# A change to a kernel

A Trainium2 kernel in Tile. Each change is traced through the code before it is run; then its result is given, and at the end why.

## The inputs

From the reference program:

~~~python
kernel_name = 'mk_adaln_d1_jaxref_r8_43ea11'
~~~

The reference program's inputs, by name, type and shape:

~~~text
L0_attn_x: float32 [4, 512, 256]
L0_attn_wq: float32 [256, 256]
L0_attn_wk: float32 [256, 64]
L0_attn_wv: float32 [256, 64]
L0_attn_wo: float32 [256, 256]
L0_ffn_gate_w: float32 [16, 256]
L0_ffn_expert_up_w: float32 [16, 352, 256]
L0_ffn_expert_down_w: float32 [16, 256, 176]
L0_ffn_shared_up_w: float32 [704, 256]
L0_ffn_shared_down_w: float32 [256, 352]
L0_c: float32 [4, 256]
L0_wmod: float32 [256, 1536]
~~~

## The kernel

This version passes the check below.

~~~python
import math
from contextlib import ExitStack
import concourse.bass as bass
import concourse.tile as tile
from concourse import mybir
from concourse.bass import ts
from concourse.masks import make_identity
from concourse._compat import with_exitstack
F32 = mybir.dt.float32
BF16 = mybir.dt.bfloat16
AF = mybir.ActivationFunctionType
ALU = mybir.AluOpType
AX = mybir.AxisListType
PSUM = bass.MemoryType.PSUM
P = 128
B, S, D = 4, 512, 256
NT = S // P
KC = D // P
NG, REP, HD = 8, 4, 8
SLOTS = 3
NPK = 3
MROW = SLOTS * HD
VW = HD + 1
E, I, TOPG, TOPK = 16, 176, 2, 4
NGRP = 4
EG = E // NGRP
NEC = E * I // P
SI = 2 * I
SCH = [(0, 128), (128, 128), (256, SI - 256)]
LN_EPS = 1e-5
NEG = -3.0e38
@with_exitstack
def kernel_body(
    ctx: ExitStack,
    tc: tile.TileContext,
    x: bass.AP,
    wq: bass.AP,
    wk: bass.AP,
    wv: bass.AP,
    wo: bass.AP,
    gate_t: bass.AP,
    up_t: bass.AP,
    down_t: bass.AP,
    sup_t: bass.AP,
    sdown_t: bass.AP,
    c_t: bass.AP,
    wmod: bass.AP,
    out: bass.AP,
):
    nc = tc.nc
    qk_scale = 1.0 / math.sqrt(HD)
    const = ctx.enter_context(tc.tile_pool(name="const", bufs=1))
    x_sb = const.tile([P, B * NT, D], F32, name="x_sb")
    x_r = x.rearrange("(n p) d -> p n d", p=P)
    out_r = out.rearrange("(n p) d -> p n d", p=P)
    nc.sync.dma_start(out=x_sb[:, 0:NT, :], in_=x_r[:, 0:NT, :])
    ident = const.tile([P, P], F32, name="ident")
    make_identity(nc, ident)
    ident_h = const.tile([P, P], BF16, name="ident_h")
    nc.gpsimd.tensor_copy(ident_h, ident)
    seen = const.tile([P, P], BF16, name="seen")
    nc.gpsimd.memset(seen, 0.0)
    nc.gpsimd.affine_select(
        out=seen,
        in_=seen,
        pattern=[[-1, P]],
        base=0,
        channel_multiplier=1,
        compare_op=ALU.is_ge,
        fill=NEG,
    )
    kscale = const.tile([P, SLOTS], F32, name="kscale")
    kbias = const.tile([P, SLOTS], F32, name="kbias")
    krow = const.tile([P, SLOTS, REP], F32, name="krow")
    for t, rows, first, value in ((kscale, HD, 0, 1.0), (kbias, 1, MROW, -1.0)):
        nc.gpsimd.memset(krow, value)
        for sign, base in ((1, -first), (-1, first + rows - 1)):
            nc.gpsimd.affine_select(
                out=krow,
                in_=krow,
                pattern=[[-sign * rows, SLOTS], [-sign * 32, REP]],
                base=base,
                channel_multiplier=sign,
                compare_op=ALU.is_ge,
                fill=0.0,
            )
        nc.vector.tensor_reduce(t, krow, AX.X, ALU.add)
    mhalf = const.tile([P, NT], F32, name="mhalf")
    nc.gpsimd.memset(mhalf, -0.5)
    before = const.tile([P, E, E], F32, name="before")
    nc.gpsimd.memset(before, 1.0)
    nc.gpsimd.affine_select(
        out=before,
        in_=before,
        pattern=[[1, E], [-1, E]],
        base=0,
        channel_multiplier=0,
        compare_op=ALU.is_gt,
        fill=0.0,
    )
    sup_sb = const.tile([P, KC, 2 * SI], F32, name="sup_sb")
    sdown_sb = const.tile([P, len(SCH), D], F32, name="sdown_sb")
    gate_sb = const.tile([P, KC, E], F32, name="gate_sb")
    mod_t = const.tile([P, KC, 4, B], F32, name="mod_t")
    g_sb = const.tile([P, B, 2, D], F32, name="g_sb")
    h2t = const.tile([P, KC, B * S], F32, name="h2t")
    cwt = const.tile([E, B * S], F32, name="cwt")
    def attention():
        with ExitStack() as ectx:
            wts = ectx.enter_context(tc.tile_pool(name="wts", bufs=1))
            wq_sb = wts.tile([P, KC, NPK, P], F32, name="wq_sb")
            wk_sb = wts.tile([P, KC, NPK, P], F32, name="wk_sb")
            wv_sb = wts.tile([P, KC, NG * HD], F32, name="wv_sb")
            wo_sb = wts.tile([P, KC, D], F32, name="wo_sb")
            vaugs = [wts.tile([P, NT, NG, 32], F32, name=f"vaug{n}") for n in range(2)]
            mpads = [wts.tile([P, NT, P], F32, name=f"mpad{n}") for n in range(2)]
            with tc.tile_pool(name="setup", bufs=1) as sp, tc.tile_pool(
                name="setup_ps", bufs=2, space=PSUM
            ) as sps:
                ct = sp.tile([P, KC, B], F32, name="ct")
                nc.sync.dma_start(out=ct, in_=c_t.rearrange("(k p) b -> p k b", p=P))
                wmod_sb = sp.tile([P, KC, 6 * D], F32, name="wmod_sb")
                nc.sync.dma_start(out=wmod_sb, in_=wmod.rearrange("(k p) n -> p k n", p=P))
                nc.sync.dma_start(out=wq_sb, in_=wq.rearrange("(k p) n m -> p k n m", p=P))
                nc.sync.dma_start(out=wk_sb, in_=wk.rearrange("(k p) n m -> p k n m", p=P))
                nc.sync.dma_start(out=wv_sb, in_=wv.rearrange("(k p) n -> p k n", p=P))
                nc.sync.dma_start(out=wo_sb, in_=wo.rearrange("(k p) n -> p k n", p=P))
                for b in range(1, B):
                    nc.sync.dma_start(
                        out=x_sb[:, b * NT : (b + 1) * NT, :], in_=x_r[:, b * NT : (b + 1) * NT, :]
                    )
                nc.sync.dma_start(out=gate_sb, in_=gate_t.rearrange("(k p) n -> p k n", p=P))
                nc.sync.dma_start(out=sup_sb, in_=sup_t.rearrange("(k p) n -> p k n", p=P))
                for n, (r0, rows) in enumerate(SCH):
                    nc.sync.dma_start(out=sdown_sb[:rows, n, :], in_=sdown_t[r0 : r0 + rows, :])
                for t in vaugs:
                    nc.gpsimd.memset(t, 0.0)
                    for g in range(NG):
                        one = VW * (g % SLOTS) + HD
                        nc.gpsimd.memset(t[:, :, g, one : one + 1], 1.0)
                for t in mpads:
                    nc.gpsimd.memset(t, 0.0)
                sct = sp.tile([P, KC, B], F32, name="sct")
                nc.scalar.activation(sct, ct, AF.Silu)
                scb = sp.tile([P, KC, B, P], F32, name="scb")
                nc.vector.tensor_copy(scb, sct.unsqueeze(3).to_broadcast([P, KC, B, P]))
                pm = sps.tile([P, KC, 4, B], F32, name="pm")
                for n in range(KC):
                    for w, part in enumerate((0, 1, 3, 4)):
                        for k in range(KC):
                            nc.tensor.matmul(
                                pm[:, n, w, :],
                                lhsT=wmod_sb[:, k, part * D + n * P : part * D + (n + 1) * P],
                                rhs=sct[:, k, :],
                                start=(k == 0),
                                stop=(k == KC - 1),
                            )
                nc.vector.tensor_copy(mod_t, pm)
                for w in (1, 3):
                    nc.vector.tensor_scalar_add(mod_t[:, :, w, :], mod_t[:, :, w, :], 1.0)
                for b in range(B):
                    pg = sps.tile([P, 2, D], F32, name="pg")
                    for w, part in enumerate((2, 5)):
                        for k in range(KC):
                            nc.tensor.matmul(
                                pg[:, w, :],
                                lhsT=scb[:, k, b, :],
                                rhs=wmod_sb[:, k, part * D : (part + 1) * D],
                                start=(k == 0),
                                stop=(k == KC - 1),
                            )
                    sign = sp.tile([P, 2, D], F32, name="sign", bufs=2)
                    nc.vector.tensor_scalar(sign, pg, 0.0, 2.0, ALU.is_ge, ALU.mult)
                    nc.vector.tensor_scalar_add(sign, sign, -1.0)
                    mag = sp.tile([P, 2, D], F32, name="mag", bufs=2)
                    nc.vector.tensor_tensor(mag, pg, sign, ALU.mult)
                    nc.vector.scalar_tensor_tensor(
                        g_sb[:, b], mag, 0.25, sign, ALU.max, ALU.mult
                    )
            work = ectx.enter_context(tc.tile_pool(name="work", bufs=2))
            ps2 = ectx.enter_context(tc.tile_pool(name="ps2", bufs=2, space=PSUM))
            psr = ectx.enter_context(tc.tile_pool(name="psr", bufs=2, space=PSUM))
            ps1 = ectx.enter_context(tc.tile_pool(name="ps1", bufs=1, space=PSUM))
            psa = ectx.enter_context(tc.tile_pool(name="psa", bufs=1, space=PSUM))
            def layernorm(b, which, dst):
                st = {}
                def stats():
                    s = work.tile([P, NT, 6], F32, name="bn")
                    mv = work.tile([P, NT, 2], F32, name="mv")
                    for i in range(NT):
                        nc.vector.bn_stats(s[:, i, :], x_sb[:, b * NT + i, :])
                        nc.vector.bn_aggr(mv[:, i, :], s[:, i, :])
                    ve = work.tile([P, NT], F32, name="ve")
                    nc.vector.tensor_scalar_add(ve, mv[:, :, 1], LN_EPS)
                    rs = work.tile([P, NT], F32, name="rs")
                    nc.gpsimd.tensor_tensor(rs, ve, mhalf, ALU.pow)
                    st.update(mv=mv, rs=rs)
                def normalize():
                    xn = work.tile([P, NT, D], F32, name="xn")
                    for i in range(NT):
                        nc.vector.tensor_scalar(
                            xn[:, i, :],
                            x_sb[:, b * NT + i, :],
                            st["mv"][:, i, 0:1],
                            st["rs"][:, i : i + 1],
                            ALU.subtract,
                            ALU.mult,
                        )
                    st["xn"] = xn
                def turn(k):
                    pt = ps1.tile([P, S], F32, name="p1")
                    for i in range(NT):
                        nc.tensor.transpose(pt[:, ts(i, P)], st["xn"][:, i, ts(k, P)], ident)
                    nc.scalar.activation(
                        dst(k),
                        pt,
                        AF.Identity,
                        bias=mod_t[:, k, 2 * which, b : b + 1],
                        scale=mod_t[:, k, 2 * which + 1, b : b + 1],
                    )
                return [stats, normalize, *[lambda k=k: turn(k) for k in range(KC)]]
            ht = {}
            def norm1(b):
                def begin():
                    ht[b] = work.tile([P, KC, S], F32, name="ht")
                steps = layernorm(b, 0, lambda k: ht[b][:, k, :])
                return [begin, *steps, lambda: project_v(b)]
            def project_v(b):
                pv = ps1.tile([P, NT, NG * HD], F32, name="p1")
                for i in range(NT):
                    for k in range(KC):
                        nc.tensor.matmul(
                            pv[:, i, :],
                            lhsT=ht[b][:, k, ts(i, P)],
                            rhs=wv_sb[:, k, :],
                            start=(k == 0),
                            stop=(k == KC - 1),
                        )
                pv = pv.rearrange("p i (g d) -> p i g d", d=HD)
                for j in range(SLOTS):
                    nc.scalar.copy(
                        vaugs[b % 2][:, :, j::SLOTS, VW * j : VW * j + HD], pv[:, :, j::SLOTS, :]
                    )
            qt, kt, qs, ys = {}, {}, {}, {}
            def slots(s):
                return range(min(SLOTS, NG - SLOTS * (s % NPK)))
            def project_q(s):
                b, n = divmod(s, NPK)
                pq = ps1.tile([P, S], F32, name="p1")
                for k in range(KC):
                    nc.tensor.matmul(
                        pq,
                        lhsT=wq_sb[:, k, n, :],
                        rhs=ht[b][:, k, :],
                        start=(k == 0),
                        stop=(k == KC - 1),
                    )
                qt[s] = work.tile([P, S], F32, name="qt", bufs=3)
                nc.scalar.copy(qt[s], pq)
            def project_k(s):
                b, n = divmod(s, NPK)
                pk = ps1.tile([P, S], F32, name="p1")
                for k in range(KC):
                    nc.tensor.matmul(
                        pk,
                        lhsT=wk_sb[:, k, n, :],
                        rhs=ht[b][:, k, :],
                        start=(k == 0),
                        stop=(k == KC - 1),
                    )
                for j in slots(s):
                    kt[s, j] = work.tile([P, S], F32, name="kt", bufs=8)
                    nc.scalar.activation(
                        kt[s, j],
                        pk,
                        AF.Identity,
                        bias=kbias[:, j : j + 1],
                        scale=kscale[:, j : j + 1],
                    )
            def row_max(s, j, i, r):
                w = (i + 1) * P
                q0 = 32 * r
                pr = psr.tile([P, S], F32, name="pr")
                nc.tensor.matmul(
                    pr[:, :w],
                    lhsT=qt[s][q0 : q0 + 32, ts(i, P)],
                    rhs=kt[s, j][q0 : q0 + 32, :w],
                    start=True,
                    stop=False,
                )
                nc.tensor.matmul(
                    pr[:, w - P : w], lhsT=ident_h, rhs=seen, start=False, stop=True
                )
                col = q0 + MROW + j
                nc.vector.tensor_reduce(
                    mpads[s % 2][:, i, col : col + 1], pr[:, :w], AX.X, ALU.max
                )
            def shift(s):
                pt = ps1.tile([P, S], F32, name="p1")
                for i in range(NT):
                    nc.tensor.transpose(pt[:, ts(i, P)], mpads[s % 2][:, i, :], ident)
                qs[s] = work.tile([P, S], F32, name="qs")
                nc.vector.tensor_tensor(qs[s], pt, qt[s], ALU.add)
            def scores(s, j, c, pair):
                w = S - c * P
                pe = ps2.tile([P, 2, S], F32, name="p2")
                for n in range(2):
                    q0 = 32 * (2 * pair + n)
                    nc.tensor.matmul(
                        pe[:, n, :w],
                        lhsT=kt[s, j][q0 : q0 + 32, ts(c, P)],
                        rhs=qs[s][q0 : q0 + 32, c * P :],
                        start=True,
                        stop=True,
                    )
                ex = work.tile([P, 2, S], F32, name="ex", bufs=6)
                nc.scalar.activation(ex[:, :, :w], pe[:, :, :w], AF.Exp, scale=qk_scale)
                nc.gpsimd.affine_select(
                    out=ex[:, :, 0:P],
                    in_=ex[:, :, 0:P],
                    pattern=[[0, 2], [1, P]],
                    base=0,
                    channel_multiplier=-1,
                    compare_op=ALU.is_ge,
                    fill=0.0,
                )
                return ex
            def weigh(s, j, c, exs, pa):
                b, n = divmod(s, NPK)
                w = S - c * P
                last = slots(s)[-1]
                for r in range(REP):
                    nc.tensor.matmul(
                        pa[32 * r : 32 * r + 32, c * P :],
                        lhsT=vaugs[b % 2][:, c, SLOTS * n + j, :],
                        rhs=exs[r // 2][:, r % 2, :w],
                        start=(j == 0 and c == 0),
                        stop=(j == last and c == NT - 1),
                        skip_group_check=True,
                    )
            def finish(s, pa):
                b, n = divmod(s, NPK)
                m = len(slots(s))
                st = {}
                def evacuate():
                    yr = work.tile([P, S], F32, name="yr")
                    nc.scalar.copy(yr, pa)
                    st["yr"] = yr
                def divide():
                    pt = ps1.tile([P, NT, P], F32, name="p1")
                    for i in range(NT):
                        nc.tensor.transpose(pt[:, i, :], st["yr"][:, ts(i, P)], ident)
                    pv = pt.rearrange("p i (r d) -> p i r d", d=32)[:, :, :, 0 : m * VW]
                    pv = pv.rearrange("p i r (j d) -> p i r j d", d=VW)
                    rc = work.tile([P, NT, REP, m], F32, name="rc")
                    nc.vector.reciprocal(rc, pv[:, :, :, :, HD])
                    if n == 0:
                        ys[b] = work.tile([P, NT, D], F32, name="y")
                    c0 = n * REP * SLOTS * HD
                    yv = ys[b][:, :, c0 : c0 + REP * m * HD]
                    yv = yv.rearrange("p i (r j d) -> p i r j d", r=REP, d=HD)
                    for i in range(NT):
                        nc.vector.tensor_tensor(
                            yv[:, i],
                            pv[:, i, :, :, 0:HD],
                            rc[:, i].unsqueeze(3).to_broadcast([P, REP, m, HD]),
                            ALU.mult,
                        )
                return evacuate, divide
            def after(b):
                st = {}
                def turn(k):
                    if k == 0:
                        st["yt"] = work.tile([P, KC, S], F32, name="yt", bufs=1)
                    pt = ps1.tile([P, S], F32, name="p1")
                    for i in range(NT):
                        nc.tensor.transpose(pt[:, ts(i, P)], ys[b][:, i, ts(k, P)], ident)
                    nc.scalar.copy(st["yt"][:, k, :], pt)
                def project(half):
                    po = ps1.tile([P, 2, D], F32, name="p1")
                    for j in range(2):
                        for k in range(KC):
                            nc.tensor.matmul(
                                po[:, j, :],
                                lhsT=st["yt"][:, k, ts(2 * half + j, P)],
                                rhs=wo_sb[:, k, :],
                                start=(k == 0),
                                stop=(k == KC - 1),
                            )
                    ao = work.tile([P, 2, D], F32, name="ao")
                    nc.vector.tensor_tensor(
                        ao, po, g_sb[:, b, 0:1, :].to_broadcast([P, 2, D]), ALU.mult
                    )
                    xs = x_sb[:, b * NT + 2 * half : b * NT + 2 * half + 2, :]
                    nc.gpsimd.tensor_tensor(xs, xs, ao, ALU.add)
                return [
                    *[lambda k=k: turn(k) for k in range(KC)],
                    *[lambda h=h: project(h) for h in range(NT // 2)],
                    *layernorm(b, 1, lambda k: h2t[:, k, ts(b, S)]),
                    *gating(b),
                ]
            def rank(vals, n, m, tag):
                vi = vals.unsqueeze(3).to_broadcast([P, n, m, m])
                vj = vals.unsqueeze(2).to_broadcast([P, n, m, m])
                gt = work.tile([P, n, m, m], F32, name=f"gt{tag}", bufs=1)
                nc.vector.tensor_tensor(gt, vj, vi, ALU.is_gt)
                eq = work.tile([P, n, m, m], F32, name=f"eq{tag}", bufs=1)
                nc.vector.tensor_tensor(eq, vj, vi, ALU.is_equal)
                nc.vector.tensor_tensor(
                    eq, eq, before[:, 0:m, 0:m].unsqueeze(1).to_broadcast([P, n, m, m]), ALU.mult
                )
                nc.vector.tensor_tensor(gt, gt, eq, ALU.add)
                rk = work.tile([P, n, m], F32, name=f"rk{tag}")
                nc.vector.tensor_reduce(rk, gt, AX.X, ALU.add)
                return rk
            def gating(b):
                st = {}
                def softmax():
                    pl = ps1.tile([P, NT, E], F32, name="p1")
                    for i in range(NT):
                        for k in range(KC):
                            nc.tensor.matmul(
                                pl[:, i, :],
                                lhsT=h2t[:, k, b * S + i * P : b * S + (i + 1) * P],
                                rhs=gate_sb[:, k, :],
                                start=(k == 0),
                                stop=(k == KC - 1),
                            )
                    mx = work.tile([P, NT], F32, name="mx")
                    nc.vector.tensor_reduce(mx, pl, AX.X, ALU.max)
                    sc = work.tile([P, NT, E], F32, name="sc")
                    nc.vector.tensor_tensor(
                        sc, pl, mx.unsqueeze(2).to_broadcast([P, NT, E]), ALU.subtract
                    )
                    nc.scalar.activation(sc, sc, AF.Exp)
                    sm = work.tile([P, NT], F32, name="sm")
                    nc.vector.tensor_reduce(sm, sc, AX.X, ALU.add)
                    nc.vector.reciprocal(sm, sm)
                    nc.vector.tensor_tensor(
                        sc, sc, sm.unsqueeze(2).to_broadcast([P, NT, E]), ALU.mult
                    )
                    st["sc"] = sc
                def groups():
                    sc = st["sc"].rearrange("p i (g e) -> p (i g) e", e=EG)
                    gs = work.tile([P, NT, NGRP], F32, name="gs")
                    nc.vector.tensor_reduce(gs.rearrange("p i g -> p (i g)"), sc, AX.X, ALU.max)
                    rk = rank(gs, NT, NGRP, "g")
                    nc.vector.tensor_scalar(rk, rk, float(TOPG), None, ALU.is_lt)
                    nc.vector.tensor_tensor(
                        sc,
                        sc,
                        rk.rearrange("p i g -> p (i g)")
                        .unsqueeze(2)
                        .to_broadcast([P, NT * NGRP, EG]),
                        ALU.mult,
                    )
                def experts():
                    sc = st["sc"]
                    rk = rank(sc, NT, E, "e")
                    cw = work.tile([P, NT, E], F32, name="cw")
                    nc.vector.scalar_tensor_tensor(cw, rk, float(TOPK), sc, ALU.is_lt, ALU.mult)
                    sm = work.tile([P, NT], F32, name="sm")
                    nc.vector.tensor_reduce(sm, cw, AX.X, ALU.add)
                    nc.vector.tensor_scalar_add(sm, sm, 1e-20)
                    nc.vector.reciprocal(sm, sm)
                    nc.vector.tensor_tensor(
                        cw, cw, sm.unsqueeze(2).to_broadcast([P, NT, E]), ALU.mult
                    )
                    st["cw"] = cw
                def turn():
                    pc = ps1.tile([P, S], F32, name="p1")
                    for i in range(NT):
                        nc.tensor.matmul(
                            pc[0:E, ts(i, P)],
                            lhsT=st["cw"][:, i, :],
                            rhs=ident,
                            start=True,
                            stop=True,
                        )
                    nc.scalar.copy(cwt[:, ts(b, S)], pc[0:E, :])
                return [softmax, groups, experts, turn]
            for step in norm1(0):
                step()
            for s in (0, 1):
                project_q(s)
                project_k(s)
            def maxes(s):
                return [(j, i, r) for j in slots(s) for i in range(NT) for r in range(REP)]
            for j, i, r in maxes(0):
                row_max(0, j, i, r)
            shift(0)
            ns = B * NPK
            post = []
            pend = []
            for s in range(ns):
                b, n = divmod(s, NPK)
                if n == 0 and b > 0:
                    pend += after(b - 1)
                if n == 0 and b + 1 < B:
                    pend += norm1(b + 1)
                pa = psa.tile([P, S], F32, name="pa")
                steps = [(j, c) for j in slots(s) for c in range(NT)]
                todo = maxes(s + 1) if s + 1 < ns else []
                total, done = len(todo), 0
                last = None
                for t, (j, c) in enumerate(steps):
                    upto = total * (t + 1) // len(steps)
                    mine, done = todo[done:upto], upto
                    half = len(mine) // 2
                    exs = [scores(s, j, c, 0)]
                    for m in mine[half:]:
                        row_max(s + 1, *m)
                    if last is not None:
                        weigh(s, *last, pa)
                    exs.append(scores(s, j, c, 1))
                    for m in mine[:half]:
                        row_max(s + 1, *m)
                    last = (j, c, exs)
                    if t == 0 and post:
                        post.pop()()
                    if s + 2 < ns and t == len(steps) - 5:
                        project_q(s + 2)
                    if s + 2 < ns and t == len(steps) - 3:
                        project_k(s + 2)
                    if t == len(steps) - 1 and s + 1 < ns:
                        shift(s + 1)
                    for step in pend[:1]:
                        pend.pop(0)()
                weigh(s, *last, pa)
                evacuate, divide = finish(s, pa)
                evacuate()
                post.append(divide)
            post.pop()()
            for step in pend + after(B - 1):
                step()
    attention()
    wp = ctx.enter_context(tc.tile_pool(name="ffn_w", bufs=1))
    fp = ctx.enter_context(tc.tile_pool(name="ffn", bufs=2))
    psf = ctx.enter_context(tc.tile_pool(name="psf", bufs=6, space=PSUM))
    pso = ctx.enter_context(tc.tile_pool(name="pso", bufs=2, space=PSUM))
    up_sb = []
    for n in range(NEC):
        t = wp.tile([P, KC, 2, P], F32, name=f"up{n}")
        nc.sync.dma_start(out=t, in_=up_t[n])
        up_sb.append(t)
    down_sb = wp.tile([P, NEC, D], F32, name="down_sb")
    down_r = down_t.rearrange("(n p) d -> p n d", p=P)
    half = NEC // 2
    nc.sync.dma_start(out=down_sb[:, :half, :], in_=down_r[:, :half, :])
    nc.sync.dma_start(out=down_sb[:, half:, :], in_=down_r[:, half:, :])
    ind = wp.tile([E, E * I], F32, name="ind")
    nc.gpsimd.memset(ind, 1.0)
    for base, sign in ((0, 1), (I - 1, -1)):
        nc.gpsimd.affine_select(
            out=ind,
            in_=ind,
            pattern=[[sign, E * I]],
            base=base,
            channel_multiplier=-sign * I,
            compare_op=ALU.is_ge,
            fill=0.0,
        )
    for b in range(B):
        hidden = []
        for n in range(len(SCH) + NEC):
            shared = n < len(SCH)
            if shared:
                r0, rows = SCH[n]
                wg = [sup_sb[:, k, r0 : r0 + rows] for k in range(KC)]
                wu = [sup_sb[:, k, SI + r0 : SI + r0 + rows] for k in range(KC)]
                wd = sdown_sb[:rows, n, :]
            else:
                e = n - len(SCH)
                rows = P
                wg = [up_sb[e][:, k, 0, :] for k in range(KC)]
                wu = [up_sb[e][:, k, 1, :] for k in range(KC)]
                wd = down_sb[:, e, :]
            pg = psf.tile([P, S], F32, name="pf")
            pu = psf.tile([P, S], F32, name="pf")
            for t, w in ((pg, wg), (pu, wu)):
                for k in range(KC):
                    nc.tensor.matmul(
                        t[:rows, :],
                        lhsT=w[k],
                        rhs=h2t[:, k, ts(b, S)],
                        start=(k == 0),
                        stop=(k == KC - 1),
                    )
            sg = fp.tile([P, S], F32, name="sg", bufs=3)
            nc.scalar.activation(sg[:rows, :], pg[:rows, :], AF.Silu)
            a = fp.tile([P, S], F32, name="a", bufs=len(SCH) + NEC + 1)
            nc.vector.tensor_tensor(a[:rows, :], sg[:rows, :], pu[:rows, :], ALU.mult)
            if not shared:
                pc = psf.tile([P, S], F32, name="pf")
                nc.tensor.matmul(
                    pc, lhsT=ind[:, ts(e, P)], rhs=cwt[:, ts(b, S)], start=True, stop=True
                )
                nc.vector.tensor_tensor(a, a, pc, ALU.mult)
            hidden.append((a, rows, wd))
        for i in range(NT):
            po = pso.tile([P, D], F32, name="po")
            for n, (a, rows, wd) in enumerate(hidden):
                nc.tensor.matmul(
                    po,
                    lhsT=a[:rows, ts(i, P)],
                    rhs=wd,
                    start=(n == 0),
                    stop=(n == len(hidden) - 1),
                )
            o = fp.tile([P, D], F32, name="o")
            nc.vector.tensor_tensor(o, po, g_sb[:, b, 1, :], ALU.mult)
            nc.gpsimd.tensor_tensor(o, o, x_sb[:, b * NT + i, :], ALU.add)
            nc.sync.dma_start(out=out_r[:, b * NT + i, :], in_=o)
def kernel(
    L0_attn_x,
    L0_attn_wq,
    L0_attn_wk,
    L0_attn_wv,
    L0_attn_wo,
    L0_ffn_gate_w,
    L0_ffn_expert_up_w,
    L0_ffn_expert_down_w,
    L0_ffn_shared_up_w,
    L0_ffn_shared_down_w,
    L0_c,
    L0_wmod,
):
    import numpy as np
    import concourse.bacc as bacc
    from concourse.bass_utils import run_bass_kernel_spmd
    up = np.asarray(L0_ffn_expert_up_w).reshape(E, 2, I, D).transpose(1, 0, 2, 3)
    up = up.reshape(2, NEC, P, KC, P)
    place = [(n, j, r) for n in range(NPK) for r in range(REP) for j in range(min(SLOTS, NG - SLOTS * n))]
    head = {x: (SLOTS * x[0] + x[1]) * REP + x[2] for x in place}
    wq = np.zeros((D, NPK, P), np.float32)
    wk = np.zeros((D, NPK, P), np.float32)
    for n, j, r in place:
        g = SLOTS * n + j
        c0 = 32 * r + HD * j
        h = head[n, j, r]
        wq[:, n, c0 : c0 + HD] = np.asarray(L0_attn_wq)[:, h * HD : (h + 1) * HD]
        wk[:, n, c0 : c0 + HD] = np.asarray(L0_attn_wk)[:, g * HD : (g + 1) * HD]
    wo = np.asarray(L0_attn_wo).reshape(NG * REP, HD, D)[[head[x] for x in place]]
    laid = {
        "x": np.asarray(L0_attn_x).reshape(B * S, D),
        "wq": wq,
        "wk": wk,
        "wv": np.asarray(L0_attn_wv),
        "wo": wo.reshape(D, D),
        "gate_t": np.asarray(L0_ffn_gate_w).T,
        "up_t": up.transpose(1, 4, 3, 0, 2),
        "down_t": np.asarray(L0_ffn_expert_down_w).transpose(0, 2, 1).reshape(E * I, D),
        "sup_t": np.asarray(L0_ffn_shared_up_w).T,
        "sdown_t": np.asarray(L0_ffn_shared_down_w).T,
        "c_t": np.asarray(L0_c).T,
        "wmod": np.asarray(L0_wmod),
    }
    nc = bacc.Bacc("TRN2", target_bir_lowering=False, num_devices=1)
    arrays, args = {}, []
    for name, a in laid.items():
        a = np.ascontiguousarray(a)
        arrays[f"in_{name}"] = a
        args.append(
            nc.dram_tensor(
                f"in_{name}", a.shape, mybir.dt.from_np(a.dtype), kind="ExternalInput"
            ).ap()
        )
    args.append(nc.dram_tensor("out_0", (B * S, D), F32, kind="ExternalOutput").ap())
    with tile.TileContext(nc) as tc:
        kernel_body(tc, *args)
    r = run_bass_kernel_spmd(nc, [arrays], core_ids=[0])
    return r.results[0]["out_0"].reshape(B, S, D)
~~~

## The check

Each version is built for the chip and then run in the instruction-level simulator with its race detector on. The run must end, and the outputs must be finite and agree with the reference within bounds. A version can fail by a data race, a semaphore race, a deadlock, NaN or inf, wrong values, a read of memory that it has not written, or a refusal by the build. The simulator fills memory that was never written with NaN and refuses most reads of bytes that still belong to an earlier tile. Tile gives a tile its slot at its first write; tiles of one tag take their slots in the order in which the code first writes them, while other ready work may be reordered; a deadlock over slots is found when the kernel is built.

## Change 1, to the kernel above

~~~diff
--- before.py
+++ after.py
@@ -19,7 +19,10 @@
 NG, REP, HD = 8, 4, 8
 SLOTS = 3
 NPK = 3
-MROW = SLOTS * HD
+PH = SLOTS * REP
+PT = 3
+QK = PT * PT * HD
+QKM = QK + PT
 VW = HD + 1
 E, I, TOPG, TOPK = 16, 176, 2, 4
 NGRP = 4
@@ -27,6 +30,7 @@
 NEC = E * I // P
 SI = 2 * I
 SCH = [(0, 128), (128, 128), (256, SI - 256)]
+CWR = 2 * 32 + E
 LN_EPS = 1e-5
 NEG = -3.0e38
 @with_exitstack
@@ -69,22 +73,6 @@
         compare_op=ALU.is_ge,
         fill=NEG,
     )
-    kscale = const.tile([P, SLOTS], F32, name="kscale")
-    kbias = const.tile([P, SLOTS], F32, name="kbias")
-    krow = const.tile([P, SLOTS, REP], F32, name="krow")
-    for t, rows, first, value in ((kscale, HD, 0, 1.0), (kbias, 1, MROW, -1.0)):
-        nc.gpsimd.memset(krow, value)
-        for sign, base in ((1, -first), (-1, first + rows - 1)):
-            nc.gpsimd.affine_select(
-                out=krow,
-                in_=krow,
-                pattern=[[-sign * rows, SLOTS], [-sign * 32, REP]],
-                base=base,
-                channel_multiplier=sign,
-                compare_op=ALU.is_ge,
-                fill=0.0,
-            )
-        nc.vector.tensor_reduce(t, krow, AX.X, ALU.add)
     mhalf = const.tile([P, NT], F32, name="mhalf")
     nc.gpsimd.memset(mhalf, -0.5)
     before = const.tile([P, E, E], F32, name="before")
@@ -104,16 +92,17 @@
     mod_t = const.tile([P, KC, 4, B], F32, name="mod_t")
     g_sb = const.tile([P, B, 2, D], F32, name="g_sb")
     h2t = const.tile([P, KC, B * S], F32, name="h2t")
-    cwt = const.tile([E, B * S], F32, name="cwt")
+    cwt = const.tile([CWR, B * S], BF16, name="cwt")
     def attention():
         with ExitStack() as ectx:
             wts = ectx.enter_context(tc.tile_pool(name="wts", bufs=1))
-            wq_sb = wts.tile([P, KC, NPK, P], F32, name="wq_sb")
-            wk_sb = wts.tile([P, KC, NPK, P], F32, name="wk_sb")
+            wq_sb = wts.tile([P, KC, D], F32, name="wq_sb")
+            wk_sb = wts.tile([P, KC, NG * HD], F32, name="wk_sb")
             wv_sb = wts.tile([P, KC, NG * HD], F32, name="wv_sb")
             wo_sb = wts.tile([P, KC, D], F32, name="wo_sb")
             vaugs = [wts.tile([P, NT, NG, 32], F32, name=f"vaug{n}") for n in range(2)]
-            mpads = [wts.tile([P, NT, P], F32, name=f"mpad{n}") for n in range(2)]
+            qx = [wts.tile([QKM, PH, S], BF16, name=f"qx{n}") for n in range(3)]
+            kx = [wts.tile([QKM, SLOTS, S], BF16, name=f"kx{n}") for n in range(3)]
             with tc.tile_pool(name="setup", bufs=1) as sp, tc.tile_pool(
                 name="setup_ps", bufs=2, space=PSUM
             ) as sps:
@@ -121,8 +110,8 @@
                 nc.sync.dma_start(out=ct, in_=c_t.rearrange("(k p) b -> p k b", p=P))
                 wmod_sb = sp.tile([P, KC, 6 * D], F32, name="wmod_sb")
                 nc.sync.dma_start(out=wmod_sb, in_=wmod.rearrange("(k p) n -> p k n", p=P))
-                nc.sync.dma_start(out=wq_sb, in_=wq.rearrange("(k p) n m -> p k n m", p=P))
-                nc.sync.dma_start(out=wk_sb, in_=wk.rearrange("(k p) n m -> p k n m", p=P))
+                nc.sync.dma_start(out=wq_sb, in_=wq.rearrange("(k p) n -> p k n", p=P))
+                nc.sync.dma_start(out=wk_sb, in_=wk.rearrange("(k p) n -> p k n", p=P))
                 nc.sync.dma_start(out=wv_sb, in_=wv.rearrange("(k p) n -> p k n", p=P))
                 nc.sync.dma_start(out=wo_sb, in_=wo.rearrange("(k p) n -> p k n", p=P))
                 for b in range(1, B):
@@ -138,8 +127,8 @@
                     for g in range(NG):
                         one = VW * (g % SLOTS) + HD
                         nc.gpsimd.memset(t[:, :, g, one : one + 1], 1.0)
-                for t in mpads:
-                    nc.gpsimd.memset(t, 0.0)
+                for t in kx:
+                    nc.gpsimd.memset(t, -1.0)
                 sct = sp.tile([P, KC, B], F32, name="sct")
                 nc.scalar.activation(sct, ct, AF.Silu)
                 scb = sp.tile([P, KC, B, P], F32, name="scb")
@@ -182,6 +171,9 @@
             psr = ectx.enter_context(tc.tile_pool(name="psr", bufs=2, space=PSUM))
             ps1 = ectx.enter_context(tc.tile_pool(name="ps1", bufs=1, space=PSUM))
             psa = ectx.enter_context(tc.tile_pool(name="psa", bufs=1, space=PSUM))
+            dram = ectx.enter_context(
+                tc.tile_pool(name="dram", bufs=2, space=bass.MemoryType.DRAM)
+            )
             def layernorm(b, which, dst):
                 st = {}
                 def stats():
@@ -224,7 +216,13 @@
                 def begin():
                     ht[b] = work.tile([P, KC, S], F32, name="ht")
                 steps = layernorm(b, 0, lambda k: ht[b][:, k, :])
-                return [begin, *steps, lambda: project_v(b)]
+                return [
+                    begin,
+                    *steps,
+                    *[lambda m=m: project_q(b, m) for m in range(KC)],
+                    lambda: project_k(b),
+                    lambda: project_v(b),
+                ]
             def project_v(b):
                 pv = ps1.tile([P, NT, NG * HD], F32, name="p1")
                 for i in range(NT):
@@ -241,90 +239,144 @@
                     nc.scalar.copy(
                         vaugs[b % 2][:, :, j::SLOTS, VW * j : VW * j + HD], pv[:, :, j::SLOTS, :]
                     )
-            qt, kt, qs, ys = {}, {}, {}, {}
+            qd, kd, mx, ys = {}, {}, {}, {}
             def slots(s):
                 return range(min(SLOTS, NG - SLOTS * (s % NPK)))
-            def project_q(s):
-                b, n = divmod(s, NPK)
+            def split(dst, src, n):
+                pt = work.tile([P, PT, S], BF16, name="pt")
+                rest = work.tile([P, S], F32, name="rest")
+                nc.scalar.copy(pt[:n, 0, :], src)
+                nc.vector.tensor_tensor(rest[:n], src, pt[:n, 0, :], ALU.subtract)
+                nc.scalar.copy(pt[:n, 1, :], rest[:n])
+                nc.vector.tensor_tensor(pt[:n, 2, :], rest[:n], pt[:n, 1, :], ALU.subtract)
+                nc.sync.dma_start(out=dst.rearrange("a p t -> p a t"), in_=pt[:n])
+            def project_q(b, m):
+                if m == 0:
+                    qd[b] = dram.tile([PT, D, S], BF16, name="qd")
                 pq = ps1.tile([P, S], F32, name="p1")
                 for k in range(KC):
                     nc.tensor.matmul(
                         pq,
-                        lhsT=wq_sb[:, k, n, :],
+                        lhsT=wq_sb[:, k, ts(m, P)],
                         rhs=ht[b][:, k, :],
                         start=(k == 0),
                         stop=(k == KC - 1),
                     )
-                qt[s] = work.tile([P, S], F32, name="qt", bufs=3)
-                nc.scalar.copy(qt[s], pq)
-            def project_k(s):
-                b, n = divmod(s, NPK)
+                split(qd[b][:, ts(m, P), :], pq, P)
+            def project_k(b):
+                kd[b] = dram.tile([PT, NG * HD, S], BF16, name="kd")
                 pk = ps1.tile([P, S], F32, name="p1")
                 for k in range(KC):
                     nc.tensor.matmul(
-                        pk,
-                        lhsT=wk_sb[:, k, n, :],
+                        pk[: NG * HD],
+                        lhsT=wk_sb[:, k, :],
                         rhs=ht[b][:, k, :],
                         start=(k == 0),
                         stop=(k == KC - 1),
                     )
-                for j in slots(s):
-                    kt[s, j] = work.tile([P, S], F32, name="kt", bufs=8)
-                    nc.scalar.activation(
-                        kt[s, j],
-                        pk,
-                        AF.Identity,
-                        bias=kbias[:, j : j + 1],
-                        scale=kscale[:, j : j + 1],
-                    )
-            def row_max(s, j, i, r):
+                split(kd[b], pk[: NG * HD], NG * HD)
+            def load(s):
+                b, n = divmod(s, NPK)
+                m = len(slots(s))
+                for i in range(PT * PT):
+                    qa = qd[b][i // PT].rearrange("(h d) t -> d h t", d=HD)
+                    ka = kd[b][i % PT].rearrange("(g d) t -> d g t", d=HD)
+                    nc.sync.dma_start(
+                        out=qx[s % 3][ts(i, HD), : m * REP, :],
+                        in_=qa[:, PH * n : PH * n + m * REP, :],
+                    )
+                    nc.sync.dma_start(
+                        out=kx[s % 3][ts(i, HD), :m, :],
+                        in_=ka[:, SLOTS * n : SLOTS * n + m, :],
+                    )
+            def row_max(s, j, i, r, n):
                 w = (i + 1) * P
-                q0 = 32 * r
-                pr = psr.tile([P, S], F32, name="pr")
+                pr = psr.tile([P, S], F32, name="pr")[:, : n * w].rearrange(
+                    "p (n w) -> p n w", n=n
+                )
+                for h in range(n):
+                    nc.tensor.matmul(
+                        pr[:, h, :],
+                        lhsT=qx[s % 3][:QK, REP * j + r + h, ts(i, P)],
+                        rhs=kx[s % 3][:QK, j, :w],
+                        start=True,
+                        stop=False,
+                        skip_group_check=True,
+                    )
                 nc.tensor.matmul(
-                    pr[:, :w],
-                    lhsT=qt[s][q0 : q0 + 32, ts(i, P)],
-                    rhs=kt[s, j][q0 : q0 + 32, :w],
-                    start=True,
-                    stop=False,
+                    pr[:, :, w - P :],
+                    lhsT=ident_h,
+                    rhs=seen.unsqueeze(1).to_broadcast([P, n, P]),
+                    start=False,
+                    stop=True,
+                    skip_group_check=True,
                 )
-                nc.tensor.matmul(
-                    pr[:, w - P : w], lhsT=ident_h, rhs=seen, start=False, stop=True
-                )
-                col = q0 + MROW + j
-                nc.vector.tensor_reduce(
-                    mpads[s % 2][:, i, col : col + 1], pr[:, :w], AX.X, ALU.max
-                )
+                if s not in mx:
+                    mx[s] = work.tile([P, NT, PH], F32, name="mx_s")
+                c0 = REP * j + r
+                nc.vector.tensor_reduce(mx[s][:, i, c0 : c0 + n], pr, AX.X, ALU.max)
+            def maxes(s):
+                return [
+                    (j, i, r, n)
+                    for j in slots(s)
+                    for i in range(NT)
+                    for n in (max(1, NT // (i + 1)),)
+                    for r in range(0, REP, n)
+                ]
             def shift(s):
-                pt = ps1.tile([P, S], F32, name="p1")
+                h = len(slots(s)) * REP
+                parts = work.tile([P, NT, PT, PH], BF16, name="mparts")
+                m = mx[s][:, :, :h]
+                for a in range(PT):
+                    nc.vector.tensor_copy(parts[:, :, a, :h], m)
+                    if a < PT - 1:
+                        nc.vector.tensor_tensor(m, m, parts[:, :, a, :h], ALU.subtract)
+                pm = ps1.tile([P, S], F32, name="p1")
                 for i in range(NT):
-                    nc.tensor.transpose(pt[:, ts(i, P)], mpads[s % 2][:, i, :], ident)
-                qs[s] = work.tile([P, S], F32, name="qs")
-                nc.vector.tensor_tensor(qs[s], pt, qt[s], ALU.add)
-            def scores(s, j, c, pair):
-                w = S - c * P
-                pe = ps2.tile([P, 2, S], F32, name="p2")
-                for n in range(2):
-                    q0 = 32 * (2 * pair + n)
                     nc.tensor.matmul(
-                        pe[:, n, :w],
-                        lhsT=kt[s, j][q0 : q0 + 32, ts(c, P)],
-                        rhs=qs[s][q0 : q0 + 32, c * P :],
+                        pm[: PT * PH, ts(i, P)],
+                        lhsT=parts[:, i, :, :].rearrange("p a h -> p (a h)"),
+                        rhs=ident_h,
                         start=True,
                         stop=True,
                     )
-                ex = work.tile([P, 2, S], F32, name="ex", bufs=6)
-                nc.scalar.activation(ex[:, :, :w], pe[:, :, :w], AF.Exp, scale=qk_scale)
-                nc.gpsimd.affine_select(
-                    out=ex[:, :, 0:P],
-                    in_=ex[:, :, 0:P],
-                    pattern=[[0, 2], [1, P]],
-                    base=0,
-                    channel_multiplier=-1,
-                    compare_op=ALU.is_ge,
-                    fill=0.0,
-                )
-                return ex
+                mrow = work.tile([PT * PH, S], BF16, name="mrow")
+                nc.scalar.copy(mrow, pm[: PT * PH])
+                for a in range(PT):
+                    nc.sync.dma_start(
+                        out=qx[s % 3][QK + a : QK + a + 1, :h, :],
+                        in_=mrow[a * PH : a * PH + h, :],
+                    )
+            def scores(s, j, c):
+                w = S - c * P
+                n = min(REP, 2 * S // w)
+                exs = []
+                for r in range(0, REP, n):
+                    pe = ps2.tile([P, 2 * S], F32, name="p2")
+                    step = S if w > S // 2 else w
+                    pe = pe[:, : n * step].rearrange("p (n w) -> p n w", n=n)[:, :, :w]
+                    for h in range(n):
+                        nc.tensor.matmul(
+                            pe[:, h, :],
+                            lhsT=kx[s % 3][:, j, ts(c, P)],
+                            rhs=qx[s % 3][:, REP * j + r + h, c * P :],
+                            start=True,
+                            stop=True,
+                        )
+                    ex = work.tile([P, 2 * S], F32, name="ex", bufs=6)
+                    ex = ex[:, : n * w].rearrange("p (n w) -> p n w", n=n)
+                    nc.scalar.activation(ex, pe, AF.Exp, scale=qk_scale)
+                    nc.gpsimd.affine_select(
+                        out=ex[:, :, 0:P],
+                        in_=ex[:, :, 0:P],
+                        pattern=[[0, n], [1, P]],
+                        base=0,
+                        channel_multiplier=-1,
+                        compare_op=ALU.is_ge,
+                        fill=0.0,
+                    )
+                    exs += [ex[:, h, :] for h in range(n)]
+                return exs
             def weigh(s, j, c, exs, pa):
                 b, n = divmod(s, NPK)
                 w = S - c * P
@@ -333,7 +385,7 @@
                     nc.tensor.matmul(
                         pa[32 * r : 32 * r + 32, c * P :],
                         lhsT=vaugs[b % 2][:, c, SLOTS * n + j, :],
-                        rhs=exs[r // 2][:, r % 2, :w],
+                        rhs=exs[r],
                         start=(j == 0 and c == 0),
                         stop=(j == last and c == NT - 1),
                         skip_group_check=True,
@@ -466,63 +518,65 @@
                     nc.vector.tensor_tensor(
                         cw, cw, sm.unsqueeze(2).to_broadcast([P, NT, E]), ALU.mult
                     )
-                    st["cw"] = cw
+                    parts = work.tile([P, NT, CWR], BF16, name="parts", bufs=1)
+                    nc.gpsimd.memset(parts, 0.0)
+                    for n in range(3):
+                        part = parts[:, :, 32 * n : 32 * n + E]
+                        nc.vector.tensor_copy(part, cw)
+                        if n < 2:
+                            nc.vector.tensor_tensor(cw, cw, part, ALU.subtract)
+                    st["cw"] = parts
                 def turn():
                     pc = ps1.tile([P, S], F32, name="p1")
                     for i in range(NT):
                         nc.tensor.matmul(
-                            pc[0:E, ts(i, P)],
+                            pc[0:CWR, ts(i, P)],
                             lhsT=st["cw"][:, i, :],
-                            rhs=ident,
+                            rhs=ident_h,
                             start=True,
                             stop=True,
                         )
-                    nc.scalar.copy(cwt[:, ts(b, S)], pc[0:E, :])
+                    nc.scalar.copy(cwt[:, ts(b, S)], pc[0:CWR, :])
                 return [softmax, groups, experts, turn]
             for step in norm1(0):
                 step()
-            for s in (0, 1):
-                project_q(s)
-                project_k(s)
-            def maxes(s):
-                return [(j, i, r) for j in slots(s) for i in range(NT) for r in range(REP)]
-            for j, i, r in maxes(0):
-                row_max(0, j, i, r)
+            load(0)
+            load(1)
+            for m in maxes(0):
+                row_max(0, *m)
             shift(0)
             ns = B * NPK
             post = []
             pend = []
             for s in range(ns):
                 b, n = divmod(s, NPK)
+                if n == 0 and b + 1 < B:
+                    pend += norm1(b + 1)
                 if n == 0 and b > 0:
                     pend += after(b - 1)
-                if n == 0 and b + 1 < B:
-                    pend += norm1(b + 1)
                 pa = psa.tile([P, S], F32, name="pa")
                 steps = [(j, c) for j in slots(s) for c in range(NT)]
                 todo = maxes(s + 1) if s + 1 < ns else []
-                total, done = len(todo), 0
+                share = sum(NT - c for _, c in steps[:-2])
+                total = sum((i + 1) * k for _, i, _, k in todo)
+                gone, given = 0, 0
                 last = None
                 for t, (j, c) in enumerate(steps):
-                    upto = total * (t + 1) // len(steps)
-                    mine, done = todo[done:upto], upto
-                    half = len(mine) // 2
-                    exs = [scores(s, j, c, 0)]
-                    for m in mine[half:]:
+                    gone += NT - c
+                    exs = scores(s, j, c)
+                    while todo and given * share < total * gone:
+                        m = todo.pop(0)
+                        given += (m[1] + 1) * m[3]
                         row_max(s + 1, *m)
                     if last is not None:
                         weigh(s, *last, pa)
-                    exs.append(scores(s, j, c, 1))
-                    for m in mine[:half]:
-                        row_max(s + 1, *m)
                     last = (j, c, exs)
                     if t == 0 and post:
                         post.pop()()
-                    if s + 2 < ns and t == len(steps) - 5:
-                        project_q(s + 2)
-                    if s + 2 < ns and t == len(steps) - 3:
-                        project_k(s + 2)
-                    if t == len(steps) - 1 and s + 1 < ns:
+                    if t == len(steps) - 3 and s + 2 < ns:
+                        load(s + 2)
+                    if t == len(steps) - 2 and s + 1 < ns:
+                        assert not todo
                         shift(s + 1)
                     for step in pend[:1]:
                         pend.pop(0)()
@@ -548,18 +602,21 @@
     half = NEC // 2
     nc.sync.dma_start(out=down_sb[:, :half, :], in_=down_r[:, :half, :])
     nc.sync.dma_start(out=down_sb[:, half:, :], in_=down_r[:, half:, :])
-    ind = wp.tile([E, E * I], F32, name="ind")
-    nc.gpsimd.memset(ind, 1.0)
-    for base, sign in ((0, 1), (I - 1, -1)):
-        nc.gpsimd.affine_select(
-            out=ind,
-            in_=ind,
-            pattern=[[sign, E * I]],
-            base=base,
-            channel_multiplier=-sign * I,
-            compare_op=ALU.is_ge,
-            fill=0.0,
-        )
+    ind = wp.tile([CWR, E * I], BF16, name="ind")
+    nc.gpsimd.memset(ind, 0.0)
+    for n in range(3):
+        rows = ind[32 * n : 32 * n + E, :]
+        nc.gpsimd.memset(rows, 1.0)
+        for base, sign in ((0, 1), (I - 1, -1)):
+            nc.gpsimd.affine_select(
+                out=rows,
+                in_=rows,
+                pattern=[[sign, E * I]],
+                base=base,
+                channel_multiplier=-sign * I,
+                compare_op=ALU.is_ge,
+                fill=0.0,
+            )
     for b in range(B):
         hidden = []
         for n in range(len(SCH) + NEC):
@@ -632,19 +689,11 @@
     up = up.reshape(2, NEC, P, KC, P)
     place = [(n, j, r) for n in range(NPK) for r in range(REP) for j in range(min(SLOTS, NG - SLOTS * n))]
     head = {x: (SLOTS * x[0] + x[1]) * REP + x[2] for x in place}
-    wq = np.zeros((D, NPK, P), np.float32)
-    wk = np.zeros((D, NPK, P), np.float32)
-    for n, j, r in place:
-        g = SLOTS * n + j
-        c0 = 32 * r + HD * j
-        h = head[n, j, r]
-        wq[:, n, c0 : c0 + HD] = np.asarray(L0_attn_wq)[:, h * HD : (h + 1) * HD]
-        wk[:, n, c0 : c0 + HD] = np.asarray(L0_attn_wk)[:, g * HD : (g + 1) * HD]
     wo = np.asarray(L0_attn_wo).reshape(NG * REP, HD, D)[[head[x] for x in place]]
     laid = {
         "x": np.asarray(L0_attn_x).reshape(B * S, D),
-        "wq": wq,
-        "wk": wk,
+        "wq": np.asarray(L0_attn_wq),
+        "wk": np.asarray(L0_attn_wk),
         "wv": np.asarray(L0_attn_wv),
         "wo": wo.reshape(D, D),
         "gate_t": np.asarray(L0_ffn_gate_w).T,
~~~

### Trace

1. The diff by hunk.
   - Constants: `PH`=12, `PT`=3, `QK`=72, `QKM`=75, `CWR`=80; `MROW` goes.
   - `kscale`, `kbias`, `krow` go; `cwt` becomes bf16 [80, 2048].
   - `wts`: flat `wq_sb`/`wk_sb`; `mpads` out; `qx`, `kx` in, three each; `kx` is memset to -1.0.
   - A DRAM pool with tags `qd`, `kd`; `norm1` now also projects q and k.
   - `split`, `project_q`, `project_k`, `load`: bf16 pieces go to DRAM and back into `qx`/`kx`.
   - `row_max`: n heads share one `pr` bank; results go to `mx_s`.
   - `shift`: tags `mparts`, `mrow`, PSUM `p1`, DMAs into `qx` rows 72..74.
   - `scores`/`weigh`: n heads per `p2` tile, one `ex` list.
   - Gating: `parts` [P, 4, 80]; `ind` bf16 [80, 2816].
   - Main loop: `load(s + 2)`, weighted sharing of maxima, `norm1` before `after`. Host: plain wq, wk.

2. Space. In `wts`, `qx` takes 3·12·512·2 = 36864 bytes and `kx` 9216; with vaugs 8192 and weights 5120, 59392. `const` comes to about 56100. `work`: ex 24576, xn, ht, y 8192 each, pt 6144, rest, yr, ao, yt 4096 each, mrow 2048, gte and eqe 8192 together, and small tags, about 86600. The total is near 202100, against about 208 KiB, so more than 10 KB is free. PSUM is 4+2+1+1 = 8 banks.

3. Do the projections precede the loads? `norm1(1)` has 9 steps, pushed at s=0 and popped one per trip, so `project_q(1, ·)` and `project_k(1)` are past by t=7. The first need is `load(3)` at s=1. At s=3, `norm1(2)` comes first in `pend`, again done by t=8. `after(0)` starts at t=9, later than `post.pop()()` at t=0, which fills the last part of `ys[0]`. The order closes.

4. `split`: `nc.scalar.copy(pt[:n, 0, :], src)` reads PSUM on ScalarE; the VectorE subtract has one PSUM input and one SBUF input, which the Trainium skill allows. All three pieces of `pt[:n]` are written before the DMA.

5. `load`: for i=0..8, rows 8i..8i+7 take q piece i//3 and k piece i%3, all nine products. Since `s % 3` equals `n`, `qx[2]` only ever holds 8 heads and heads 8..11 of it are never read by `scores` or `row_max`. `kx` rows 72..74 keep -1.0. Closed.

6. `row_max`, i=0: w=128, n=4. Four matmuls with `start=True` write columns 0..511 of one bank, then one with `start=False` adds `seen`. Does each start clear the bits of its neighbours? The PSUM page of the Trainium skill says that a first matmul clears bits over the whole 2 KiB bank in the quadrants written. So after h=3, only h=3's columns have the bit set; for h=0..2 the mask matmul overwrites scores with 0 or NEG. The same holds for i=1, n=2, h=0, columns 128..255. For i=2 and 3, n=1 and nothing is lost.

7. Consequence of step 6: the row maximum for those heads becomes 0, or the maximum of 0 and earlier columns. The shift cancels between numerator and the ones column of `vaugs`, since both use the same exponentials. The output changes only where the exponentials overflow or all underflow, which depends on score sizes; the inputs' scale is not printed. A genuine fault in the intended maximum, but its visible effect is not certain.

8. `shift(0)`: h=12. `tensor_copy(parts[:, :, a, :h], m)` for a=0,1,2 writes all of [P, 4, 3, 12]. The matmul takes `lhsT=parts[:, i, :, :].rearrange("p a h -> p (a h)")`, 36 columns, all written; `pm[:36]` and `mrow` are full. `shift(1)`: the same with h=12.

9. `shift(2)`, called at s=1, t=10: `slots(2)` is `range(min(3, 8 - 6))`, two slots, so h=8. The copies write only columns 0..7 of each of the three pieces. Who writes `parts[:, :, a, 8:12]`? The tile is made anew by `work.tile([P, NT, PT, PH], BF16, name="mparts")` and there is no memset of it; no other line writes it. Yet the matmul's `lhsT` is `parts[:, i, :, :]` without a cut to `:h`, so it reads columns 8..11, 20..23 and 32..35, twelve of the 36.

10. Is that region harmless leftover? `mparts` has two slots: s=0 in the first, s=1 in the second, s=2 in the first again. Those bytes were written under the s=0 tile, not this one, so the read is of bytes that still belong to an earlier tile, which the simulator refuses. The later `mrow[a * PH : a * PH + h, :]` drops the useless rows, so values would not suffer, but the read itself happens on every schedule. All 12 writes that could cover it are bounded by `:h`.

11. `mx_s` itself: for s=2, `m = mx[s][:, :, :h]` reads only 8 columns, each written by `row_max` for j=0,1 and all i. Closed. The DMA to `qx` row 72+a has an out of [1, h, 512] against an in of [h, 512]; element counts agree. Whether the builder insists on equal ranks is not shown by the printed lines, so no finding.

12. `scores`: w=512 and 384 give n=2 at step 512; w=256 gives n=4 at step 256; w=128 gives n=4 at step 128. No head crosses a bank. Each matmul is its own complete group, so bit clearing loses nothing. `rhs` is 75 rows of `qx`, with rows 72..74 filled by `shift`.

13. The sharing loop: at t=len-3, `gone` equals `share`, so the while loop empties `todo`; `assert not todo` at len-2 holds.

14. Gating `parts` is memset whole before its strips, so its 80-column read is covered: the memset that `mparts` does not get. `ind` is memset whole, with strips at partitions 0, 32 and 64.

15. Ranking: the certain fault is the unwritten part of `mparts`, met at `shift(2)`. The bit clearing in `row_max` comes earlier in time but yields finite shifts that cancel unless scores are large. Forecast: the run stops at the matmul in `shift(2)` on a read of bytes that the tile never wrote.

Verdict before the run: it reads memory that it has not written, or goes out of bounds (chance of passing: 5 in 100).

### Result

The version read memory that it had not written, or went out of bounds.

~~~text
RuntimeError: Attempt to read data for sbuf tensor mparts_1216 (id: 112) accessed memory that's potentially conflicting with
  - mparts_489 (line 328, id: 56)
~~~

## Trying a fix

Steps 9 and 10 found it: `mparts_1216` is likely `shift(2)`'s tile, `mparts_489` likely `shift(0)`'s. A repair must write columns 8..11; a whole-tile memset keeps `lhsT` contiguous. Step 6's bit clearing is a separate fault, mended by letting only `h == 0` start the bank.

~~~diff
--- before.py
+++ after.py
@@ -300,5 +300,5 @@
                         lhsT=qx[s % 3][:QK, REP * j + r + h, ts(i, P)],
                         rhs=kx[s % 3][:QK, j, :w],
-                        start=True,
+                        start=(h == 0),
                         stop=False,
                         skip_group_check=True,
@@ -327,4 +327,5 @@
                 h = len(slots(s)) * REP
                 parts = work.tile([P, NT, PT, PH], BF16, name="mparts")
+                nc.gpsimd.memset(parts, 0.0)
                 m = mx[s][:, :, :h]
                 for a in range(PT):
~~~

The memset writes all 36 columns per block before the copies, so `lhsT` reads only its own tile, and no space is added. With one start per `pr` bank, later heads overwrite under clear bits and the mask adds to every head. That relies on the heads' matmuls keeping their order in the TensorE queue. The remaining risk is a later fault in values or in the DRAM round trip, which the early stop may have hidden. Chance of passing: 83 in 100.

The patched version passed the check.

The pass confirms the memset; the `start=(h == 0)` hunk was not tested alone, and the patched version was not run on a chip. "A repair must write columns 8..11" is too strong: cutting `lhsT`, and with it the rows of `pm` and `mrow`, to the written columns would also end the read. The memset cures the read, since every column read is now written. It costs an extra Pool write in all 12 `shift` calls, though only the four with h=8 need it.

## Why change 1 failed

The checker's rule decides: a tile's new slot does not inherit what an earlier tile wrote there, so every column that a matmul reads has to be written under the present tile. Before the change, each of the two `mpads` was one lasting tile, cleared whole by `nc.gpsimd.memset(t, 0.0)`, so every column had been written under that tile.

On a chip (not run) the output would not suffer by the code: each stationary column feeds only its own output row, and `mrow[a * PH : a * PH + h, :]` drops the twelve stale rows. Only the checker objects.

The trace in hindsight. Steps 9 and 10 decided it, with the right cause. One count is false: step 10, "All 12 writes that could cover it"; one `shift` call makes three `tensor_copy` writes into the tile, one per a. These counts recheck: 59392 bytes in `wts`, nine `norm1` steps, `todo` empty at len-3.

The pass settles for the simulator the doubt of step 11, the ranks of the DMA into `qx`. It leaves step 7 open: the patched version changes the starts of `row_max` as well, so the printed runs do not show whether the scores lost in step 6 would have spoiled the output. By the PSUM page of the Trainium skill step 6 holds, and `start=(h == 0)` removes that loss.

To carry over. When a tile sized for the full head count is filled only to `:h` in a short round, check that each reader, a matmul operand included, is cut to the same width or that the rest of the tile is written first, even if the surplus rows are dropped afterwards.
